# A change to a kernel

A Trainium2 kernel in raw Bass. Each change is traced through the code before it is run; then its result is given, and at the end why.

## The inputs

From the reference program:

~~~python
kernel_name = 'mk_rec_standalone_d1_rec_r8_d56f49'
~~~

The reference program's inputs, by name, type and shape:

~~~text
r_feature_vals: float32 [1024, 39]
r_feature_ids: int32 [1024, 39]
L0_rec_emb: float32 [125000, 16]
L0_rec_bias_emb: float32 [125000, 1]
L0_rec_cin_W0: float32 [200, 1521]
L0_rec_cin_b0: float32 [200]
L0_rec_cin_W1: float32 [200, 3900]
L0_rec_cin_b1: float32 [200]
L0_rec_cin_W2: float32 [200, 3900]
L0_rec_cin_b2: float32 [200]
L0_rec_dnn_W0: float32 [400, 624]
L0_rec_dnn_b0: float32 [400]
L0_rec_dnn_W1: float32 [400, 400]
L0_rec_dnn_b1: float32 [400]
L0_rec_fc_W: float32 [1, 800]
L0_rec_fc_b: float32 [1]
~~~

## The kernel

This version passes the check below. Parts that the changes do not touch are left out, as marked.

~~~python
from contextlib import ExitStack
import concourse.bass as bass
from concourse import mybir
P = 128
BATCH = 1024
FIELDS = 39
DIM = 16
VOCAB = 125000
EMB_COLS = DIM + 1
OUTS = 200
HID = 100
DNN = 400
TILES = BATCH // P
CHUNKS = TILES * DIM
SHIFTS = FIELDS // 2 + 1
PAIRS = SHIFTS * FIELDS
K_LAYER = [PAIRS, HID * FIELDS, HID * FIELDS]
KT = [-(-(k + 1) // P) for k in K_LAYER]
COL0 = [2 * OUTS * sum(KT[:n]) for n in range(3)]
QUARTER = 32
H_QUARTER = HID // 4
Q_COLS = QUARTER * KT[1]
GROUP = 4
DENSE_K = [FIELDS * DIM, DNN]
# ... lines 25 to 30 stand in the diff
ALU = mybir.AluOpType
ACT = mybir.ActivationFunctionType
AX_X = mybir.AxisListType.X
H_MAIN = 96
M_MAIN = 31
M_ALL = 60
XT_COLS = 64
ONE = FIELDS
BLOCK_M = 8
LAST_T = KT[1] - 1
SPARE = 24
L0_ROWS = 3 * FIELDS
L0_SLOTS = KT[0] + 1
ORDER = [("P", 0), ("D", 0), ("D", 1), ("P", 1), ("D", 2), ("D", 3), ("P", 2), ("D", 4), ("D", 5), ("P", 3),
         ("D", 6), ("D", 7), ("P", 4), ("D", 8), ("D", 9), ("P", 5), ("D", 10), ("D", 11)]
LAST = CHUNKS - 1
PRING, DRING, BANKS = 3, 4, 3
def layer_of(kind, g):
    return g // 2 if kind == "P" else 1 + g // 6
def tiles_of(kind, g):
    if kind == "P":
        return range(GROUP * (g % 2), min(GROUP * (g % 2) + GROUP, KT[0] if g < 2 else KT[1]))
    return range(2 * GROUP + GROUP * (g % 6), min(3 * GROUP + GROUP * (g % 6), KT[1]))
def present(i):
    if not isinstance(i, int):
# ... lines 56 to 62 stand in the diff
    first = {-1: 0, 0: 2, CHUNKS - 1: 6 * (CHUNKS - 1) - 2, CHUNKS: 6 * CHUNKS - 6}
    return first.get(i, 6 * i) + k
def d_num(i, d):
    if not isinstance(i, int):
# ... lines 67 to 76 left out
def rec_kernel(nc, x_store, vals, ids, table, w0_ab, w0_ba, w1, w2, d0, d0_b, d1, d1_b, fc_w, fc_b, out):
    with ExitStack() as ctx:
        def sb(name, shape, dt):
            return ctx.enter_context(nc.sbuf_tensor(name, shape, dt))
        def sem(name):
            return ctx.enter_context(nc.semaphore(name))
        W = sb("W", [P, 2 * OUTS * sum(KT)], F32R)
        xrep = sb("xrep", [P, 2, KT[1], P], F32)
        l0x = sb("l0x", [P, L0_SLOTS, P], F32)
        prod_p = sb("prod_p", [P, PRING, GROUP * P], F32)
# ... lines 87 to 90 left out
        raw = sb("raw", [P, FIELDS * EMB_COLS], F32)
        xin = sb("xin", [P, DIM, XT_COLS], F32)
        xt = sb("xt", [P, DIM, 2, QUARTER], F32)
        val = sb("val", [P, TILES * FIELDS], F32)
        idi = sb("idi", [P, TILES * FIELDS], I32)
        idx = sb("idx", [P, FIELDS], I32)
        fbias = sb("fbias", [P, TILES * FIELDS], F32)
        ident = sb("ident", [P, P], F32)
# ... lines 99 to 109 left out
        odd = [None, sb("odd1", [P, 3, OUTS], F32), sb("odd2", [P, 3, OUTS], F32)]
        idf = prod_p[:, 0, 0:TILES * FIELDS]
        neg = prod_p[:, 1, 0:TILES * FIELDS]
# ... lines 113 to 117 left out
        at = COL0[1] + DKT * 2 * DNN
# ... lines 119 to 131 left out
        D_PIECES = [(0, 3, D0_AT), (3, NK, D0_AT + 3 * DNN), (NK, NK + 2, 0), (NK + 2, DKT, 3 * BLOCK_M * P)]
# ... lines 133 to 135 left out
        dense_spent = acc_lo[:].rearrange("p n o -> p (n o)")[:, 0:DNN]
        acc = [ctx.enter_context(nc.psum_tensor(f"acc{n}", [P, 512], F32)) for n in range(3)]
        hrep = [ctx.enter_context(nc.psum_tensor(f"hrep{n + 1}", [P, 4, P], F32)) for n in range(2)]
        prod_d = [ctx.enter_context(nc.psum_tensor(f"prod_d{n}", [P, GROUP * P], F32)) for n in range(BANKS)]
# ... lines 140 to 146 stand in the diff
        dense_in = x_store.rearrange("a b -> (a b)").rearrange("(k r n) -> k r n", k=TILES, n=P)
        s_small = sem("small_loaded")
        s_fc = sem("fc_loaded")
        s_lin = [sem(f"weights_in_rows{n}") for n in range(3)]
        s_w = [sem(f"weights_loaded{n}") for n in range(3)]
        s_pad = sem("pads_set")
        s_wsum = sem("w0_summed")
# ... lines 154 to 160 stand in the diff
        s_idx = sem("idx_copied")
        s_gather = sem("rows_gathered")
# ... lines 163 to 169 stand in the diff
        s_prod_d = sem("d_products")
        s_hi_p = sem("p_high")
        s_hi_d = sem("d_high")
        s_lo_p = sem("p_low")
# ... lines 174 to 202 left out
        def weights(layer):
            return W[:, COL0[layer]:COL0[layer] + KT[layer] * 2 * OUTS].rearrange(
                "p (k two o) -> p k two o", two=2, o=OUTS)
        def raw_weights(layer, a, b):
            if layer == 0:
                return raw0[0][:, a:b, :]
            if a >= ODD:
# ... lines 210 to 254 stand in the diff
                for j in range(3):
                    x = field_rows(c, 0, M_ALL)
                    sp.dma_start(l0x[FIELDS * j:FIELDS * (j + 1), 0, :],
                                 bass.AP(tensor=x.tensor, offset=x.offset, ap=[[P, FIELDS], [1, P]])).then_inc(
                                     s_l0x, 16)
                    x = field_rows(c, KT[0] * j, FIELDS)
                    sp.dma_start(l0x[FIELDS * j:FIELDS * (j + 1), 1:L0_SLOTS, :],
                                 bass.AP(tensor=x.tensor, offset=x.offset,
                                         ap=[[P, FIELDS], [P, KT[0]], [1, P]])).then_inc(s_l0x, 16)
            def load_block(c, buf, e):
                n = min(BLOCK_M, M_MAIN - BLOCK_M * e)
                t0 = BLOCK_M * e
                sp.dma_start(xrep[0:H_MAIN, buf, t0:t0 + n, :].rearrange("p t n -> p (t n)"),
                             field_rows(c, t0, n).partition_broadcast(H_MAIN)).then_inc(s_xblk[e], 16)
                if e < 3:
                    sp.dma_start(xrep[H_MAIN:P, buf, t0:t0 + BLOCK_M, :].rearrange("p t n -> p (t n)"),
# ... lines 271 to 278 stand in the diff
                    waited()
                    load_layer0(i + 2)
                full = 2 in present(i)
                if full:
                    sp.wait_ge(s_prod_d, d_num(i, 7) + 1)
                    waited()
                load_block(i + 1, buf, 1)
                if full:
                    sp.wait_ge(s_prod_d, d_num(i, 9) + 1)
                    waited()
                load_block(i + 1, buf, 2)
                if full:
                    sp.wait_ge(s_prod_p, p_num(i, 5) + 1)
                    waited()
                load_block(i + 1, buf, 0)
                if full:
# ... lines 295 to 327 stand in the diff
            sp.dma_start(dense_bias[:, 0:DNN], d0_b.partition_broadcast(P)).then_inc(s_dbias, 16)
            sp.dma_start(dense_bias[:, DNN:2 * DNN], d1_b.partition_broadcast(P)).then_inc(s_dbias, 16)
            whole, rest = DENSE_K[0] // P, DENSE_K[0] % P
            def load_dense(tile):
                to = dx[tile].rearrange("p (t n) -> p t n", n=P)
# ... lines 333 to 338 stand in the diff
            for a, b, at in D_PIECES[0:2]:
                sp.dma_start(dense_raw(a, b, at), d0[:, a:b, :]).then_inc(s_draw[0], 16)
            sp.wait_ge(s_prod_p, p_num(LAST, 5) + 1)
            sp.wait_ge(s_prod_d, d_num(LAST, 11) + 1)
            for a, b, at in D_PIECES[2:4]:
                sp.dma_start(dense_raw(a, b, at), d1[:, a - NK:b - NK, :]).then_inc(s_draw[1], 16)
            sp.wait_ge(s_prod_p, p_num(CHUNKS, 5) + 1)
            sp.wait_ge(s_prod_d, d_num(CHUNKS, 11) + 1)
# ... lines 347 to 352 left out
        def _(pool):
            def waited():
                pool.sem_inc(s_mark, 1)
            def copy_idx(tile, nth):
                nc.gpsimd.tensor_copy(idx[:], idi[:, bass.ds(tile * FIELDS, FIELDS)]).then_inc(s_idx, 1)
                pool.wait_ge(s_idx, nth)
                waited()
            def gather(m):
                nc.gpsimd.indirect_dma_start(
                    out=raw[:, m * EMB_COLS:(m + 1) * EMB_COLS], out_offset=None, in_=table,
                    in_offset=bass.IndirectOffsetOnAxis(ap=idx[:, m:m + 1], axis=0)).then_inc(s_gather, 16)
            def scale(tile, reuse):
                pool.wait_ge(s_gather, tile * (16 * FIELDS) + 16 * FIELDS)
                waited()
                if reuse:
                    pool.wait_ge(s_xt, tile)
                    waited()
                rows = raw[:].rearrange("p (m d) -> p d m", d=EMB_COLS)
                v = val[:, bass.ds(tile * FIELDS, FIELDS)]
                more = M_ALL - FIELDS
                nc.gpsimd.tensor_tensor(xin[:, :, 0:FIELDS], rows[:, 0:DIM, :],
                                        v.unsqueeze(1).broadcast_to([P, DIM, FIELDS]), ALU.mult).then_inc(s_xin, 1)
                nc.gpsimd.tensor_tensor(xin[:, :, FIELDS:M_ALL], rows[:, 0:DIM, 0:more],
                                        v[:, 0:more].unsqueeze(1).broadcast_to([P, DIM, more]),
                                        ALU.mult).then_inc(s_xin, 1)
                nc.gpsimd.tensor_tensor(fbias[:, bass.ds(tile * FIELDS, FIELDS)], rows[:, DIM, :], v,
                                        ALU.mult).then_inc(s_xin, 1)
                pool.wait_ge(s_xin, 3 * tile + 3)
                waited()
# ... lines 382 to 388 stand in the diff
                elif k == 4:
                    pool.wait_ge(s_hrep[1], i * 2 - 1)
                if some(n - 2):
                    pool.wait_ge(s_lo_p, n - 2)
                a, count = tiles[0], len(tiles)
                to = prod_p[:, p_slot(i, k), 0:count * P].rearrange("p (t n) -> p t n", n=P)
# ... lines 395 to 400 left out
            def low(i, k):
                n, slot, cols = p_num(i, k), p_slot(i, k), len(tiles_of("P", k)) * P
                pool.wait_ge(s_hi_p, n + 1)
                nc.gpsimd.tensor_tensor(xlo_p[:, slot, 0:cols], prod_p[:, slot, 0:cols],
                                        xhi_p[:, slot, 0:cols].bitcast(F32), ALU.subtract).then_inc(s_lo_p, 1)
            def p_groups(i):
                return [g for kind, g in step_order(i) if kind == "P"]
            def step(i, par, ahead, rows=()):
                mine = p_groups(i)
                for at, k in enumerate(mine):
                    for m in rows[at * len(rows) // len(mine):(at + 1) * len(rows) // len(mine)]:
                        gather(m)
                    if at + 1 < len(mine):
                        product(i, par, mine[at + 1])
# ... lines 415 to 448 stand in the diff
            product(CHUNKS, 0, p_groups(CHUNKS)[0])
            step(CHUNKS, 0, None)
            pool.wait_ge(s_lo_p, p_num(CHUNKS, 5) + 1)
            nc.gpsimd.memset(prod_p[:, 0:2, DNN:GROUP * P], 0.0).then_inc(s_dpad, 1)
            def dense_weights_low(n):
                a, b, at = D_PIECES[n]
# ... lines 455 to 467 left out
        def _(pe):
# ... lines 469 to 471 left out
            def multiply(i, kind, g):
                layer, tiles = layer_of(kind, g), tiles_of(kind, g)
                c = i + 1 - layer
                if kind == "P":
                    pe.wait_ge(s_lo_p, p_num(i, g) + 1)
                    slot, hi_ring, lo_ring, done = p_slot(i, g), xhi_p, xlo_p, s_mm_p
                else:
                    pe.wait_ge(s_lo_d, d_num(i, g) + 1)
                    slot, hi_ring, lo_ring, done = d_slot(i, g), xhi_d, xlo_d, s_mm_d
# ... lines 481 to 488 stand in the diff
                    start, end = first and n == 0, last and t == tiles[-1]
                    if layer > 0 and t == LAST_T:
                        mm = pe.matmul(acc[layer][:, 0:2 * OUTS], hi, w, start=start, stop=end,
# ... lines 492 to 494 left out
                mm.then_inc(done, 1)
            def turn(l, c, i):
                pe.wait_ge(s_hbuf[l], c + 1)
                if not isinstance(c, int) or c > 0:
                    pe.wait_ge(s_prod_d, d_num(i, 5 + 6 * l) + 1)
                pe.transpose(hrep[l][:, 0, :], hbuf[l][:], ident[:]).then_inc(s_turn[l], 1)
            def step(i):
                layers = present(i)
                for kind, g in step_order(i):
                    multiply(i, kind, g)
                    if (kind, g) == ("P", 3) and 2 in layers and 0 in layers:
                        turn(0, i + 1, i)
                    if (kind, g) == ("D", 10) and 1 in layers:
                        turn(1, i, i)
                if layers == (0,) or layers == (0, 1):
# ... lines 510 to 517 stand in the diff
            with pe.Fori(2, LAST - 1) as i:
                step(i)
            step(LAST - 1)
            step(LAST)
            step(CHUNKS)
            def dense_first(tile):
                bank, s = acc[tile % 2], tile % 3
# ... lines 525 to 542 left out
            def dense_second(tile):
                bank, s = hrep[tile % 2][:].rearrange("p s n -> p (s n)"), tile % 2
# ... lines 545 to 563 left out
                    dense_turn(tile - 1)
            dense_turn(TILES - 1)
            dense_second(TILES - 2)
# ... lines 567 to 582 stand in the diff
                for to, src in zip(raw0, (lin_ab, lin_ba)):
                    for j in range(3):
                        n = min(KT[0], SHIFTS - KT[0] * j)
                        act.dma_start(to[FIELDS * j:FIELDS * (j + 1), 0:n, :],
# ... lines 587 to 621 stand in the diff
                    n, slot = p_num(i, g), p_slot(i, g)
                    act.wait_ge(s_prod_p, n + 1)
                    if some(n - (PRING - 1)):
                        act.wait_ge(s_mm_p, n - (PRING - 1))
                    nc.scalar.activation(xhi_p[:, slot, 0:cols], prod_p[:, slot, 0:cols], ACT.Copy).then_inc(s_hi_p, 1)
                else:
                    n, slot = d_num(i, g), d_slot(i, g)
                    act.wait_ge(s_prod_d, n + 1)
                    if some(n - (DRING - 1)):
                        act.wait_ge(s_mm_d, n - (DRING - 1))
                    nc.scalar.activation(xhi_d[:, slot, 0:cols], prod_d[d_bank(i, g)][:, 0:cols],
                                         ACT.Copy).then_inc(s_hi_d, 1)
# ... lines 634 to 662 left out
            def step(i):
                layers = present(i)
# ... lines 665 to 670 left out
                for kind, g in step_order(i):
                    if kind == "D":
                        high(i, kind, g)
                    elif g != p_groups[-1]:
# ... lines 675 to 680 stand in the diff
                        spread(1, i - 1, i - 1)
                    if (kind, g) == ("D", 4) and 0 in layers:
                        low_copy(0, i + 1, i)
# ... lines 684 to 705 left out
            def dense_weights_high(n):
                a, b, at = D_PIECES[n]
                act.wait_ge(s_draw[n // 2], 32)
                act.wait_ge(s_mm_p, p_num(LAST, 3) + 1)
                nc.scalar.activation(dense_w[:, a:b, 0, :], dense_raw(a, b, at), ACT.Copy).then_inc(s_dwhi, 1)
            def dense_high(tile):
                act.wait_ge(s_dx[tile], 32)
                if tile >= 3:
                    act.wait_ge(s_da, tile - 2)
# ... lines 715 to 732 stand in the diff
            step(LAST - 1)
            step(LAST)
            step(CHUNKS)
# ... lines 736 to 742 left out
            for tile in range(TILES):
# ... lines 744 to 746 left out
                nc.scalar.activation(dense_h[tile % 2][:, 0:DNN], acc[tile % 2][:, 0:DNN], ACT.Relu).then_inc(s_dh, 1)
                if tile + 3 < TILES:
                    dense_high(tile + 3)
                act.wait_ge(s_dt, tile + 1)
                if tile >= 2:
                    act.wait_ge(s_db, tile - 1)
# ... lines 753 to 786 stand in the diff
                    if layer > 0 and a == ODD:
                        nc.vector.tensor_tensor(lo[64:P, 2, :], hi[64:P, 2, :].bitcast(F32),
                                                hi[64:P, 2, :].bitcast(F32), ALU.subtract)
                        nc.vector.tensor_tensor(lo[0:64, 2, :], src[0:64, 2, :], hi[0:64, 2, :].bitcast(F32),
                                                ALU.subtract)
                        src, hi, lo = src[:, 0:2, :], hi[:, 0:2, :], lo[:, 0:2, :]
                    nc.vector.tensor_tensor(lo, src, hi.bitcast(F32), ALU.subtract).then_inc(s_wlo, 1)
            def product(i, par, d):
                n, layer, tiles = d_num(i, d), layer_of("D", d), tiles_of("D", d)
# ... lines 796 to 802 stand in the diff
                to = prod_d[d_bank(i, d)][:, 0:count * P].rearrange("p (t n) -> p t n", n=P)
                if d % 6 == 5:
                    h = hrep[layer - 1][:, 1:1 + count, :]
# ... lines 806 to 808 left out
                nc.vector.tensor_tensor(to, h, xrep[:, (par + layer - 1) % 2, a:a + count, :],
                                        ALU.mult).then_inc(s_prod_d, 1)
            def low(i, d):
                n, slot, bank = d_num(i, d), d_slot(i, d), prod_d[d_bank(i, d)]
                count = len(tiles_of("D", d))
# ... lines 814 to 821 left out
            def evacuate(layer, c):
# ... lines 823 to 827 left out
                nc.vector.scalar_tensor_tensor(
                    out=spent[:, 0:n], in0=acc[layer][:, o:o + n], scalar=0.0, in1=fcw[:, f:f + n],
                    op0=ALU.max, op1=ALU.mult,
                    accum_out=part[:, bass.ds(c + layer * CHUNKS, 1)]).then_inc(s_dot[layer], 1)
            def d_groups(i):
                return [g for kind, g in step_order(i) if kind == "D"]
            def step(i, par, ahead):
                layers, mine = present(i), d_groups(i)
                for at, d in enumerate(mine):
                    if at + 2 < len(mine):
                        product(i, par, mine[at + 2])
# ... lines 839 to 844 stand in the diff
                        evacuate(0, i + 1)
                    if d == 9 and 1 in layers:
                        evacuate(1, i)
                if layers == (0, 1):
# ... lines 849 to 870 stand in the diff
            evacuate(2, LAST - 1)
            product(CHUNKS, 0, d_groups(CHUNKS)[0])
            product(CHUNKS, 0, d_groups(CHUNKS)[1])
# ... lines 874 to 876 left out
            def dense_first_sum(tile):
                bank = acc[tile % 2][:, 0:DNN]
                dve.wait_ge(s_da, tile + 1)
                nc.vector.tensor_tensor(bank, bank, dense_bias[:, 0:DNN], ALU.add).then_inc(s_dasum, 1)
# ... lines 881 to 884 left out
            def dense_dot(tile):
                bank = hrep[tile % 2][:].rearrange("p s n -> p (s n)")[:, 0:DNN]
# ... lines 887 to 924 left out
        full = np.zeros((tiles * P, rows.shape[1]), np.float32)
# ... lines 926 to 935 left out
        used = H_QUARTER * FIELDS
        full = np.zeros((4, Q_COLS, OUTS), np.float32)
        full[:, :used] = a[f"L0_rec_cin_W{n}"].T.reshape(4, used, OUTS)
        full[0, used] = a[f"L0_rec_cin_b{n}"]
# ... lines 940 to 965 left out
~~~

## The check

Each version is built for the chip and then run in the instruction-level simulator with its race detector on. The run must end, and the outputs must be finite and agree with the reference within bounds. A version can fail by a data race, a semaphore race, a deadlock, NaN or inf, wrong values, a read of memory that it has not written, or a refusal by the build. The simulator fills memory that was never written with NaN and refuses most reads of bytes that still belong to an earlier tile.

## Change 1, to the kernel above

~~~diff
--- before.py
+++ after.py
@@ -25,6 +25,7 @@
 ROWS = [[P] * k for k in KT] + [[min(P, k - t) for t in range(0, k, P)] for k in DENSE_K]
 FIRST, SECOND = 3, 4
 DKT = len(ROWS[FIRST]) + len(ROWS[SECOND])
+EARLY = 4
 F32 = mybir.dt.float32
 F32R = mybir.dt.float32r
 I32 = mybir.dt.int32
@@ -56,7 +57,10 @@
         return (0, 1, 2)
     return tuple(n for n in range(3) if 0 <= i + 1 - n <= LAST)
 def step_order(i):
-    return [g for g in ORDER if layer_of(*g) in present(i)]
+    order = [g for g in ORDER if layer_of(*g) in present(i)]
+    if isinstance(i, int) and i == 0:
+        order.sort(key=lambda g: layer_of(*g))
+    return order
 def p_num(i, k):
     if not isinstance(i, int):
         return i * 6 + k
@@ -140,7 +144,6 @@
         def dram(name, shape):
             return nc.dram_tensor(name, shape, F32, kind="Internal").ap()
         xs = dram("xs", (CHUNKS, M_ALL, P))
-        xe = dram("xe", (CHUNKS, QUARTER, 6, P))
         lin_ab = dram("lin_ab", (KT[0] * P, OUTS))
         lin_ba = dram("lin_ba", (KT[0] * P, OUTS))
         lin = [None, dram("lin1", (HID * FIELDS, OUTS)), dram("lin2", (HID * FIELDS, OUTS))]
@@ -154,7 +157,12 @@
         s_whi = sem("weights_high")
         s_wlo = sem("weights_low")
         s_ident = sem("ident_set")
-        s_one = sem("ones_stored")
+        s_ids_in = sem("ids_loaded")
+        s_xt0 = sem("first_inputs_turned")
+        s_x0 = sem("first_inputs_stored")
+        s_pairs = sem("first_pairs_laid_out")
+        s_pt = sem("first_pairs_turned")
+        s_l0c = sem("first_layer0_inputs")
         s_ids = sem("ids_step")
         s_mark = sem("pool_waited")
         s_mark_sp = sem("sync_waited")
@@ -163,7 +171,7 @@
         s_xin = sem("inputs_scaled")
         s_xt = sem("inputs_turned")
         s_xs = sem("inputs_stored")
-        s_xe = sem("input_extras_stored")
+        s_din = sem("dense_inputs_stored")
         s_l0x = sem("layer0_inputs_loaded")
         s_xblk = [sem(f"input_block{n}_loaded") for n in range(4)]
         s_prod_p = sem("p_products")
@@ -210,45 +218,74 @@
                 return odd[layer][:, a - ODD:b - ODD, :]
             return weights(layer)[:, a:b, 1, :].bitcast(F32)
         ODD = KT[1] - 3
-        PIECES = [[(0, KT[0])]] + 2 * [[(0, 8), (8, 16), (16, ODD), (ODD, KT[1])]]
+        BLOCK_SEM = [32, 32, 32, 64]
+        PIECES = [[(0, KT[0])]] + 2 * [[(8, 16), (0, 8), (16, ODD), (ODD, KT[1])]]
         W_DONE = [1, 5, 9]
         LIN_DMAS = [2, 8, 8]
-        W_DMAS = [7, 17, 17]
+        W_DMAS = [7, 13, 13]
+        W2_AT = {3: 0, 4: 1, 5: 2, 6: 3}
+        W2_NEEDED = {("D", 6): 6, ("P", 4): 7, ("D", 8): 8, ("D", 11): 9}
+        def pairs(c):
+            return xrep[:, 1, :, :].rearrange("p t n -> p (t n)")[
+                :, c * L0_SLOTS * L0_ROWS:(c + 1) * L0_SLOTS * L0_ROWS].rearrange("p (s r) -> p s r", r=L0_ROWS)
+        def rows_of_weights(engine, layer, src):
+            used = H_QUARTER * FIELDS
+            full = used // QUARTER
+            for q in range(4):
+                rows = lin[layer][used * q:used * (q + 1), :]
+                engine.dma_start(rows[0:full * QUARTER, :].rearrange("(t s) o -> s t o", s=QUARTER),
+                                 src[QUARTER * q:QUARTER * (q + 1), 0:full, :]).then_inc(s_lin[layer], 16)
+                engine.dma_start(rows[full * QUARTER:used, :],
+                                 src[QUARTER * q:QUARTER * q + used - full * QUARTER, full, :]).then_inc(
+                                     s_lin[layer], 16)
+        def load_weights(engine, layer, src):
+            engine.wait_ge(s_lin[layer], 16 * LIN_DMAS[layer])
+            to, rest = raw_weights(layer, 0, ODD), odd[layer]
+            rows = lin[layer].rearrange("(h m) o -> h m o", m=FIELDS)
+            s = s_w[layer]
+            engine.dma_start(to[0:H_MAIN, :, :], rows[0:H_MAIN, 0:ODD, :]).then_inc(s, 16)
+            engine.dma_start(rest[0:H_MAIN, 0:2, :], rows[0:H_MAIN, ODD:LAST_T, :]).then_inc(s, 16)
+            for e in range(3):
+                engine.dma_start(to[H_MAIN:P, BLOCK_M * e:BLOCK_M * (e + 1), :],
+                                 rows[QUARTER * e:QUARTER * (e + 1), M_MAIN:FIELDS, :]).then_inc(s, 16)
+            for i in range(4):
+                engine.dma_start(to[H_MAIN + i:P:4, SPARE:ODD, :],
+                                 rows[H_MAIN + i, 0:QUARTER, :].rearrange("(j t) o -> j t o", t=4)).then_inc(s, 16)
+            engine.dma_start(rest[H_MAIN:P - 4, 0, :],
+                             rows[H_MAIN:HID, QUARTER:FIELDS, :].rearrange("i j o -> j i o")).then_inc(s, 16)
+            bias = H_QUARTER * FIELDS
+            engine.dma_start(rest[P - 4:P - 3, 0, :],
+                             src[bias % QUARTER:bias % QUARTER + 1, bias // QUARTER, :]).then_inc(s, 16)
+            engine.dma_start(rest[H_MAIN:P, 1, :], rows[64:H_MAIN, LAST_T, :]).then_inc(s, 16)
+            engine.dma_start(rest[:, 2, :],
+                             rows[0:64, LAST_T, :].unsqueeze(0).broadcast_to([2, 64, OUTS])).then_inc(s, 16)
         @block.sync
         def _(sp):
             def waited():
                 sp.sem_inc(s_mark_sp, 1)
-            sp.dma_start(idi[:], ids.rearrange("(p t) m -> p (t m)", p=P)).then_inc(s_small, 16)
+            sp.dma_start(idi[:], ids.rearrange("(p t) m -> p (t m)", p=P)).then_inc(s_ids_in, 16)
             sp.dma_start(val[:], vals.rearrange("(p t) m -> p (t m)", p=P)).then_inc(s_small, 16)
+            rows_of_weights(sp, 1, w1)
             sp.dma_start(fcw[:], fc_w.partition_broadcast(P)).then_inc(s_fc, 16)
             sp.dma_start(fcb[:], fc_b.partition_broadcast(P)).then_inc(s_fc, 16)
             sp.wait_ge(s_pad, 1)
-            sp.dma_start(xe[:, QUARTER - 4:QUARTER, 4, :],
-                         prod_p[:, 2, :].rearrange("p (r n) -> p r n", n=P)).then_inc(s_one, 16)
+            load_weights(sp, 1, w1)
+            def store_rows(first, at, count, done):
+                for q in range(4):
+                    for j, n in ((0, QUARTER), (1, M_ALL - QUARTER)):
+                        sp.dma_start(
+                            xs[bass.ds(first + at, count), QUARTER * j:QUARTER * j + n,
+                               QUARTER * q:QUARTER * (q + 1)].rearrange("d c b -> c d b"),
+                            xt[QUARTER * q:QUARTER * q + n, at:at + count, j, :]).then_inc(done, 16)
             def store_inputs(tile):
                 sp.wait_ge(s_xt, tile + 1)
                 waited()
-                for q in range(4):
-                    for j, n in ((0, QUARTER), (1, M_ALL - QUARTER)):
-                        sp.dma_start(
-                            xs[bass.ds(tile * DIM, DIM), QUARTER * j:QUARTER * j + n,
-                               QUARTER * q:QUARTER * (q + 1)].rearrange("d c b -> c d b"),
-                            xt[QUARTER * q:QUARTER * q + n, :, j, :]).then_inc(s_xs, 16)
-            def spread_inputs(tile):
+                store_rows(tile * DIM, 0, DIM, s_xs)
+            def store_dense_inputs(tile):
                 sp.wait_ge(s_xs, tile * 128 + 128)
                 waited()
-                to = xe[bass.ds(tile * DIM, DIM), :, :, :]
-                rows = xs[bass.ds(tile * DIM, DIM), :, :]
-                for i in range(4):
-                    sp.dma_start(to[:, i:QUARTER:4, 0:4, :].rearrange("d j t n -> d j (t n)"),
-                                 rows[:, 0:QUARTER, :].rearrange("d (j t) n -> d j (t n)", t=4)).then_inc(s_xe, 16)
-                    sp.dma_start(to[:, i:QUARTER - 4:4, 4, :],
-                                 rows[:, QUARTER:FIELDS, :]).then_inc(s_xe, 16)
-                sp.dma_start(to[:, :, 5, :], rows[:, LAST_T, :].unsqueeze(1).broadcast_to(
-                    [DIM, QUARTER, P])).then_inc(s_xe, 16)
                 sp.dma_start(dense_in[bass.ds(tile, 1), :, :].rearrange("k (d m) n -> (k d) m n", m=FIELDS),
-                             rows[:, 0:FIELDS, :]).then_inc(s_xe, 16)
-            XE_DMAS = 10
+                             xs[bass.ds(tile * DIM, DIM), 0:FIELDS, :]).then_inc(s_din, 16)
             def field_rows(c, at, count):
                 return xs[bass.ds(c, 1), at:at + count, :].rearrange("c m n -> (c m n)")
             def load_layer0(c):
@@ -271,8 +308,16 @@
                                  field_rows(c, M_MAIN, BLOCK_M).partition_broadcast(QUARTER)).then_inc(
                                      s_xblk[e], 16)
                 else:
-                    sp.dma_start(xrep[H_MAIN:P, buf, SPARE:SPARE + 6, :],
-                                 xe[bass.ds(c, 1), :, :, :].squeeze(0)).then_inc(s_xblk[e], 16)
+                    x = field_rows(c, 0, M_ALL)
+                    sp.dma_start(xrep[H_MAIN:P, buf, SPARE:SPARE + 4, :].rearrange("p t n -> p (t n)"),
+                                 bass.AP(tensor=x.tensor, offset=x.offset,
+                                         ap=[[4 * P, 8], [0, 4], [1, 4 * P]])).then_inc(s_xblk[e], 16)
+                    x = field_rows(c, QUARTER, M_ALL - QUARTER)
+                    sp.dma_start(xrep[H_MAIN:P - 4, buf, SPARE + 4, :],
+                                 bass.AP(tensor=x.tensor, offset=x.offset,
+                                         ap=[[P, 7], [0, 4], [1, P]])).then_inc(s_xblk[e], 16)
+                    sp.dma_start(xrep[H_MAIN:P, buf, SPARE + 5, :],
+                                 field_rows(c, LAST_T, 1).partition_broadcast(QUARTER)).then_inc(s_xblk[e], 16)
             def step(i, buf):
                 if not isinstance(i, int) or i + 2 <= LAST:
                     sp.wait_ge(s_prod_p, p_num(i, 1) + 1)
@@ -295,33 +340,29 @@
                     sp.wait_ge(s_prod_d, d_num(i, 11) + 1)
                     waited()
                 load_block(i + 1, buf, 3)
-            store_inputs(0)
-            sp.wait_ge(s_xs, 128)
-            load_layer0(0)
+            sp.wait_ge(s_xt0, 1)
+            store_rows(0, 0, EARLY, s_x0)
+            sp.wait_ge(s_x0, 128)
             sp.wait_ge(s_wlo, W_DONE[0])
-            for e in (1, 2, 0):
+            for e in (1, 2, 0, 3):
                 load_block(0, 0, e)
-            spread_inputs(0)
-            sp.wait_ge(s_prod_p, p_num(-1, 1) + 1)
-            load_layer0(1)
-            sp.wait_ge(s_one, 16)
-            sp.wait_ge(s_xe, 16 * XE_DMAS)
-            load_block(0, 0, 3)
-            for e in (1, 2, 0, 3):
-                sp.wait_ge(s_xblk[e], 32)
-                load_block(1, 1, e)
+            sp.wait_ge(s_pt, 4)
             sp.wait_ge(s_prod_p, p_num(0, 1) + 1)
             load_layer0(2)
+            for e in (1, 2, 0, 3):
+                sp.wait_ge(s_xblk[e], BLOCK_SEM[e])
+                load_block(1, 1, e)
+            load_weights(sp, 2, w2)
+            sp.wait_ge(s_xt, 1)
+            store_rows(0, EARLY, DIM - EARLY, s_xs)
+            store_dense_inputs(0)
             step(1, 0)
             with sp.Fori(0, TILES - 1) as k:
                 for j in range(DIM):
-                    if j == 9:
+                    if j == 10:
                         store_inputs(k + 1)
-                    if j == 10:
-                        spread_inputs(k + 1)
-                    if j == 12:
-                        sp.wait_ge(s_xe, (k + 2) * (16 * XE_DMAS))
-                        waited()
+                    if j == 11:
+                        store_dense_inputs(k + 1)
                     step(k * DIM + (j + 2), (j + 1) % 2)
             for i in range(2 + DIM * (TILES - 1), LAST):
                 step(i, (i + 1) % 2)
@@ -333,6 +374,7 @@
                 sp.dma_start(to[:, 0:whole, :],
                              dense_in[tile, 0:whole * P, :].rearrange("(t p) n -> p t n", p=P)).then_inc(s_dx[tile], 16)
                 sp.dma_start(to[0:rest, whole, :], dense_in[tile, whole * P:DENSE_K[0], :]).then_inc(s_dx[tile], 16)
+            sp.wait_ge(s_din, 16 * TILES)
             load_dense(0)
             load_dense(1)
             sp.wait_ge(s_prod_d, d_num(LAST, 9) + 1)
@@ -382,7 +424,10 @@
             def product(i, par, k):
                 n, layer, tiles = p_num(i, k), layer_of("P", k), tiles_of("P", k)
                 if k == 0:
-                    pool.wait_ge(s_l0x, (i + 2) * 96)
+                    if isinstance(i, int) and i < 1:
+                        pool.wait_ge(s_l0c, (i + 2) * 2)
+                    else:
+                        pool.wait_ge(s_l0x, i * 96)
                 elif k == 2:
                     pool.wait_ge(s_hrep[0], (i + 1) * 2 - 1)
                     pool.wait_ge(s_xblk[0], (i + 1) * 32)
@@ -415,34 +460,36 @@
                     elif ahead is not None:
                         product(i + 1, 1 - par, ahead)
                     low(i, k)
-            FREE_AT = 7
+            FREE_AT = 8
+            COUNTS = [2] * 5 + [3] * 9 + [2]
+            BEFORE = sum(COUNTS[0:DIM - 1 - FREE_AT])
             def gathers(j):
-                for m in range(FIELDS):
-                    if m * (DIM - 1) // FIELDS == (j - FREE_AT - 1) % DIM:
+                n = (j - FREE_AT - 1) % DIM
+                if j != FREE_AT:
+                    for m in range(sum(COUNTS[0:n]), sum(COUNTS[0:n + 1])):
                         gather(m)
             nc.gpsimd.memset(ident[:], 0.0).then_inc(s_ident, 1)
             pool.wait_ge(s_ident, 1)
             nc.gpsimd.affine_select(out=ident[:], in_=ident[:], compare_op=ALU.not_equal, fill=1.0, base=0,
                                     pattern=[[-1, P]], channel_multiplier=1).then_inc(s_ident, 1)
             pool.wait_ge(s_ids, 4)
-            copy_idx(0, 1)
             for m in range(FIELDS):
                 gather(m)
-            pool.wait_ge(s_pad, 1)
-            scale(0, False)
-            copy_idx(1, 2)
+            pool.wait_ge(s_ids, 8)
+            pool.wait_ge(s_gather, 16 * FIELDS)
+            copy_idx(1, 1)
+            pool.wait_ge(s_xin, 3)
+            gather(0)
             product(-1, 1, 0)
             step(-1, 1, 0)
-            pool.wait_ge(s_one, 16)
-            early = [m for m in range(FIELDS) if m * (DIM - 1) // FIELDS < DIM - 1 - FREE_AT]
-            step(0, 0, 0, early[0:12])
-            step(1, 1, 0, early[12:])
+            step(0, 0, 0, range(1, 10))
+            step(1, 1, 0, range(10, BEFORE))
             with pool.Fori(0, TILES - 1) as k:
                 for j in range(DIM):
                     gathers(j)
                     if j == FREE_AT:
                         scale(k + 1, True)
-                        copy_idx((k + 2) % TILES, k + 3)
+                        copy_idx((k + 2) % TILES, k + 2)
                     step(k * DIM + (j + 2), j % 2, 0)
             for i in range(2 + DIM * (TILES - 1), CHUNKS):
                 step(i, i % 2, p_groups(i + 1)[0] if i < LAST else None)
@@ -481,8 +528,10 @@
                 first, last = (kind, g) in (("P", 0), ("D", 0), ("D", 6)), (kind, g) in (("P", 1), ("P", 3), ("D", 11))
                 if first and some(c):
                     pe.wait_ge((s_hbuf[0], s_hbuf[1], s_dot[2])[layer], c)
-                if first and isinstance(i, int) and c == 0:
+                if first and layer < 2 and isinstance(i, int) and c == 0:
                     pe.wait_ge(s_wlo, W_DONE[layer])
+                if layer == 2 and isinstance(i, int) and i == 1 and (kind, g) in W2_NEEDED:
+                    pe.wait_ge(s_wlo, W2_NEEDED[(kind, g)])
                 for n, t in enumerate(tiles):
                     w = W[:, COL0[layer] + t * 2 * OUTS:COL0[layer] + (t + 1) * 2 * OUTS]
                     hi, lo = hi_ring[:, slot, n * P:(n + 1) * P], lo_ring[:, slot, n * P:(n + 1) * P]
@@ -510,8 +559,16 @@
                     turn(0, i + 1, i)
                 if layers == (0, 1):
                     turn(1, i, i)
+            def first_inputs(c, banks):
+                pe.wait_ge(s_pairs, 2 * c + 2)
+                for n in range(L0_SLOTS):
+                    t = pe.transpose(banks[n // 4][0:L0_ROWS, n % 4 * P:(n % 4 + 1) * P], pairs(c)[:, n, :], ident[:])
+                    if n % 4 == 3:
+                        t.then_inc(s_pt, 1)
             pe.wait_ge(s_ident, 2)
             pe.wait_ge(s_pad, 1)
+            first_inputs(0, (prod_d[0], prod_d[1]))
+            first_inputs(1, (prod_d[2], acc[2]))
             step(-1)
             step(0)
             step(1)
@@ -567,16 +624,6 @@
             dense_second(TILES - 1)
         @block.scalar
         def _(act):
-            def rows_of_weights(layer, src):
-                used = H_QUARTER * FIELDS
-                full = used // QUARTER
-                for q in range(4):
-                    rows = lin[layer][used * q:used * (q + 1), :]
-                    act.dma_start(rows[0:full * QUARTER, :].rearrange("(t s) o -> s t o", s=QUARTER),
-                                  src[QUARTER * q:QUARTER * (q + 1), 0:full, :]).then_inc(s_lin[layer], 16)
-                    act.dma_start(rows[full * QUARTER:used, :],
-                                  src[QUARTER * q:QUARTER * q + used - full * QUARTER, full, :]).then_inc(
-                                      s_lin[layer], 16)
             def load_layer0_weights():
                 act.wait_ge(s_lin[0], 16 * LIN_DMAS[0])
                 act.wait_ge(s_pad, 1)
@@ -587,35 +634,13 @@
                                       src[KT[0] * FIELDS * j:KT[0] * FIELDS * j + n * FIELDS, :].rearrange(
                                           "(t a) o -> a t o", a=FIELDS)).then_inc(s_w[0], 16)
                 act.dma_start(raw0[0][L0_ROWS:L0_ROWS + 1, 0, :], lin_ab[PAIRS:PAIRS + 1, :]).then_inc(s_w[0], 16)
-            def load_weights(layer, src):
-                act.wait_ge(s_lin[layer], 16 * LIN_DMAS[layer])
-                to, rest = raw_weights(layer, 0, ODD), odd[layer]
-                rows = lin[layer].rearrange("(h m) o -> h m o", m=FIELDS)
-                s = s_w[layer]
-                act.dma_start(to[0:H_MAIN, :, :], rows[0:H_MAIN, 0:ODD, :]).then_inc(s, 16)
-                act.dma_start(rest[0:H_MAIN, 0:2, :], rows[0:H_MAIN, ODD:LAST_T, :]).then_inc(s, 16)
-                for e in range(3):
-                    act.dma_start(to[H_MAIN:P, BLOCK_M * e:BLOCK_M * (e + 1), :],
-                                  rows[QUARTER * e:QUARTER * (e + 1), M_MAIN:FIELDS, :]).then_inc(s, 16)
-                for i in range(4):
-                    act.dma_start(to[H_MAIN + i:P:4, SPARE:ODD, :],
-                                  rows[H_MAIN + i, 0:QUARTER, :].rearrange("(j t) o -> j t o", t=4)).then_inc(s, 16)
-                    act.dma_start(rest[H_MAIN + i:P - 4:4, 0, :],
-                                  rows[H_MAIN + i, QUARTER:FIELDS, :]).then_inc(s, 16)
-                bias = H_QUARTER * FIELDS
-                act.dma_start(rest[P - 4:P - 3, 0, :],
-                              src[bias % QUARTER:bias % QUARTER + 1, bias // QUARTER, :]).then_inc(s, 16)
-                act.dma_start(rest[H_MAIN:P, 1, :], rows[64:H_MAIN, LAST_T, :]).then_inc(s, 16)
-                for half in range(2):
-                    act.dma_start(rest[64 * half:64 * half + 64, 2, :], rows[0:64, LAST_T, :]).then_inc(s, 16)
-            def split_weights(layer):
+            def split_weights(layer, n):
+                a, b = PIECES[layer][n]
                 if layer == 0:
                     act.wait_ge(s_wsum, 1)
                 else:
                     act.wait_ge(s_w[layer], 16 * W_DMAS[layer])
-                for a, b in PIECES[layer]:
-                    nc.scalar.activation(weights(layer)[:, a:b, 0, :], raw_weights(layer, a, b),
-                                         ACT.Copy).then_inc(s_whi, 1)
+                nc.scalar.activation(weights(layer)[:, a:b, 0, :], raw_weights(layer, a, b), ACT.Copy).then_inc(s_whi, 1)
             def high(i, kind, g):
                 cols = len(tiles_of(kind, g)) * P
                 if kind == "P":
@@ -675,6 +700,10 @@
                         high(i, kind, g + 1)
                     elif 1 in layers and 2 in present(i + 1) and present(i + 1) != (2,):
                         high(i + 1, kind, 0 if 0 in present(i + 1) else 2)
+                    elif layers == (0,):
+                        high(i + 1, kind, 0)
+                    if isinstance(i, int) and i == 1 and kind == "D" and g in W2_AT:
+                        split_weights(2, W2_AT[g])
                     if (kind, g) == ("D", 2) and 1 in layers and not (isinstance(i, int) and i < 2):
                         low_copy(2, i - 2, i - 1)
                     if (kind, g) == ("D", 3) and 1 in layers and inner:
@@ -715,18 +744,14 @@
                 nc.scalar.activation(dx_hi[tile % 3], dx[tile], ACT.Copy).then_inc(s_dxhi, 1)
             act.dma_start(lin_ab.rearrange("(t p) o -> p t o", p=P), w0_ab).then_inc(s_lin[0], 16)
             act.dma_start(lin_ba.rearrange("(t p) o -> p t o", p=P), w0_ba).then_inc(s_lin[0], 16)
-            rows_of_weights(1, w1)
             load_layer0_weights()
-            load_weights(1, w1)
-            rows_of_weights(2, w2)
-            split_weights(0)
-            load_weights(2, w2)
+            split_weights(0, 0)
+            for n in range(len(PIECES[1])):
+                split_weights(1, n)
+            rows_of_weights(act, 2, w2)
             high(-1, "P", 0)
             step(-1)
-            split_weights(1)
-            high(0, "P", 0)
             step(0)
-            split_weights(2)
             step(1)
             with act.Fori(2, LAST - 1) as i:
                 step(i)
@@ -753,34 +778,68 @@
                 nc.scalar.activation(dh_hi[tile % 2], prod_d[tile % 2][:], ACT.Copy).then_inc(s_dhhi, 1)
         @block.vector
         def _(dve):
-            dve.wait_ge(s_small, 32)
-            nc.vector.tensor_copy(idf, idi[:]).then_inc(s_ids, 1)
-            dve.wait_ge(s_ids, 1)
-            nc.vector.tensor_scalar(neg, idf, 0.0, float(VOCAB), ALU.is_lt, ALU.mult).then_inc(s_ids, 1)
-            dve.wait_ge(s_ids, 2)
-            nc.vector.tensor_tensor(idf, idf, neg, ALU.add).then_inc(s_ids, 1)
-            dve.wait_ge(s_ids, 3)
-            nc.vector.tensor_scalar(idi[:], idf, 0.0, float(VOCAB - 1), ALU.max, ALU.min).then_inc(s_ids, 1)
+            def table_rows(cols, to, nth):
+                f, n = idf[:, cols], neg[:, cols]
+                if nth > 0:
+                    dve.wait_ge(s_ids, nth)
+                nc.vector.tensor_copy(f, idi[:, cols]).then_inc(s_ids, 1)
+                dve.wait_ge(s_ids, nth + 1)
+                nc.vector.tensor_scalar(n, f, 0.0, float(VOCAB), ALU.is_lt, ALU.mult).then_inc(s_ids, 1)
+                dve.wait_ge(s_ids, nth + 2)
+                nc.vector.tensor_tensor(f, f, n, ALU.add).then_inc(s_ids, 1)
+                dve.wait_ge(s_ids, nth + 3)
+                nc.vector.tensor_scalar(to, f, 0.0, float(VOCAB - 1), ALU.max, ALU.min).then_inc(s_ids, 1)
+            dve.wait_ge(s_ids_in, 16)
+            table_rows(slice(0, FIELDS), idx[:], 0)
+            table_rows(slice(0, TILES * FIELDS), idi[:], 4)
             for n in range(2):
                 nc.vector.memset(raw0[n], 0.0)
             for layer in (1, 2):
                 nc.vector.memset(odd[layer][H_MAIN:P, 0, :], 0.0)
             for buf in range(2):
-                nc.vector.memset(xrep[H_MAIN:P, buf, LAST_T, :], 1.0)
-            assert 2 * KT[0] * OUTS <= LAST_T * P
+                for t in (SPARE + 4, LAST_T):
+                    nc.vector.memset(xrep[H_MAIN:P, buf, t, :], 1.0)
+            assert 2 * KT[0] * OUTS <= (SPARE + 4) * P
             for l in range(2):
                 nc.vector.memset(hrep[l][H_MAIN:P, 1, :], 1.0)
             nc.vector.memset(l0x[H_MAIN:P, :, :], 1.0)
-            nc.vector.memset(xin[:, :, M_ALL:XT_COLS], 0.0)
-            nc.vector.memset(prod_p[:, 2, :], 1.0).then_inc(s_pad, 1)
-            def turn_inputs(tile, reuse):
+            nc.vector.memset(xin[:, :, M_ALL:XT_COLS], 0.0).then_inc(s_pad, 1)
+            def first_scale():
+                dve.wait_ge(s_small, 16)
+                dve.wait_ge(s_gather, 16 * FIELDS)
+                rows = raw[:].rearrange("p (m d) -> p d m", d=EMB_COLS)
+                v, more = val[:, 0:FIELDS], M_ALL - FIELDS
+                nc.vector.tensor_tensor(xin[:, :, 0:FIELDS], rows[:, 0:DIM, :],
+                                        v.unsqueeze(1).broadcast_to([P, DIM, FIELDS]), ALU.mult).then_inc(s_xin, 1)
+                nc.vector.tensor_tensor(xin[:, :, FIELDS:M_ALL], rows[:, 0:DIM, 0:more],
+                                        v[:, 0:more].unsqueeze(1).broadcast_to([P, DIM, more]),
+                                        ALU.mult).then_inc(s_xin, 1)
+                nc.vector.tensor_tensor(fbias[:, 0:FIELDS], rows[:, DIM, :], v, ALU.mult).then_inc(s_xin, 1)
+            def turn(a, b, done):
+                nc.vector.transpose(xt[:, a:b, :, :].rearrange("p d j s -> p (d j) s"),
+                                    xin[:, a:b, :].rearrange("p d (j s) -> p (d j) s", s=QUARTER)).then_inc(done, 1)
+            def turn_inputs(tile):
                 dve.wait_ge(s_xin, tile * 3 + 3)
-                if reuse:
-                    dve.wait_ge(s_xs, tile * 128)
-                nc.vector.transpose(xt[:].rearrange("p d j s -> p (d j) s"),
-                                    xin[:].rearrange("p d (j s) -> p (d j) s", s=QUARTER)).then_inc(s_xt, 1)
-            def split_weights(layer):
-                for n, (a, b) in enumerate(PIECES[layer]):
+                dve.wait_ge(s_xs, tile * 128)
+                turn(0, DIM, s_xt)
+            def lay_out_pairs(c):
+                to = pairs(c).rearrange("p s (j a) -> p s j a", a=FIELDS)
+                x = xin[:, c, 0:M_ALL]
+                nc.vector.tensor_copy(to[:, 0, :, :], x[:, 0:FIELDS].unsqueeze(1).broadcast_to(
+                    [P, 3, FIELDS])).then_inc(s_pairs, 1)
+                nc.vector.tensor_copy(to[:, 1:L0_SLOTS, :, :], bass.AP(
+                    tensor=x.tensor, offset=x.offset,
+                    ap=[x.ap[0], [1, KT[0]], [KT[0], 3], [1, FIELDS]])).then_inc(s_pairs, 1)
+            def first_layer0(c, banks):
+                if c > 0:
+                    dve.wait_ge(s_prod_p, 2 * c)
+                for n, bank in enumerate(banks):
+                    dve.wait_ge(s_pt, 2 * c + n + 1)
+                    nc.vector.tensor_copy(l0x[0:L0_ROWS, 4 * n:4 * n + 4, :].rearrange("p s n -> p (s n)"),
+                                          bank[0:L0_ROWS, :]).then_inc(s_l0c, 1)
+            def split_weights(layer, pieces):
+                for n in pieces:
+                    a, b = PIECES[layer][n]
                     done = W_DONE[layer] - len(PIECES[layer]) + n + 1
                     dve.wait_ge(s_whi, done)
                     src, hi, lo = raw_weights(layer, a, b), weights(layer)[:, a:b, 0, :], weights(layer)[:, a:b, 1, :]
@@ -796,7 +855,7 @@
                 if d % 6 == 0:
                     dve.wait_ge(s_hrep[layer - 1], (i + 2 - layer) * 2)
                 if d in (0, 2, 4):
-                    dve.wait_ge(s_xblk[1 + d // 2], (i + 1) * 32)
+                    dve.wait_ge(s_xblk[1 + d // 2], (i + 1) * BLOCK_SEM[1 + d // 2])
                 if some(n - (BANKS - 1)):
                     dve.wait_ge(s_lo_d, n - (BANKS - 1))
                 a, count = tiles[0], len(tiles)
@@ -839,6 +898,8 @@
                     elif at + 2 - len(mine) < len(ahead):
                         product(i + 1, 1 - par, ahead[at + 2 - len(mine)])
                     low(i, d)
+                    if isinstance(i, int) and i == 1 and d in W2_AT:
+                        split_weights(2, [W2_AT[d]])
                     if d == 3 and 1 in layers and not (isinstance(i, int) and i < 2):
                         evacuate(2, i - 2)
                     if d == 5 and 0 in layers:
@@ -849,22 +910,28 @@
                     evacuate(1, i)
             dve.wait_ge(s_w[0], 16 * W_DMAS[0])
             nc.vector.tensor_tensor(raw0[0], raw0[0], raw0[1], ALU.add).then_inc(s_wsum, 1)
-            split_weights(0)
-            turn_inputs(0, False)
+            split_weights(0, [0])
+            split_weights(1, range(len(PIECES[1])))
+            first_scale()
+            dve.wait_ge(s_xin, 2)
+            lay_out_pairs(0)
+            turn(0, EARLY, s_xt0)
+            lay_out_pairs(1)
+            first_layer0(0, (prod_d[0], prod_d[1]))
+            turn(EARLY, DIM, s_xt)
+            first_layer0(1, (prod_d[2], acc[2]))
             dve.wait_ge(s_fc, 32)
             evacuate(0, 0)
-            split_weights(1)
             product(0, 0, 0)
             product(0, 0, 1)
             step(0, 0, [])
-            split_weights(2)
             product(1, 1, 0)
             product(1, 1, 1)
             step(1, 1, [0, 1])
             with dve.Fori(0, TILES - 1) as k:
                 for j in range(DIM):
-                    if j == 8:
-                        turn_inputs(k + 1, True)
+                    if j == 9:
+                        turn_inputs(k + 1)
                     step(k * DIM + (j + 2), j % 2, [0, 1])
             for i in range(2 + DIM * (TILES - 1), CHUNKS):
                 step(i, i % 2, d_groups(i + 1)[0:2] if i < LAST else [])
~~~

### Trace

1. Hunks in order.
- Constants: `EARLY = 4`. `step_order(0)` is sorted by layer.
- `xe` is removed. Semaphores `s_one` and `s_xe` go. `s_ids_in`, `s_xt0`, `s_x0`, `s_pairs`, `s_pt`, `s_l0c` and `s_din` arrive.
- `PIECES`, `W_DMAS` and `BLOCK_SEM` change. `pairs(c)` views `xrep[:, 1]`. Weight loading moves mostly to SP.
- SP: `store_rows` is split at chunk 4, spare blocks load straight from `xs`, the start is reordered, and the loop stores sit at j = 10 and 11.
- Pool: `s_l0c` gates i < 1, `FREE_AT = 8`, `COUNTS`, and the first scale is removed.
- PE: `first_inputs` writes prod_d[0..2] and acc[2]; `W2_NEEDED` is added.
- ACT: per-piece splits, plus `high(i + 1, kind, 0)` when layers == (0,).
- DVE: `table_rows`, ones memsets, `first_scale`, pairs, `first_layer0`, and layer-2 splits inside step 1.

2. Numbers: KT = [7, 31, 31], L0_SLOTS = 8, L0_ROWS = 117, LAST_T = 30, ODD = 28. `pairs(1)` ends at column 2·936 = 1872 of 3968, below the ones at t = 28 (column 3584).

3. Row ids. `table_rows(0:39, idx, 0)` raises `s_ids` to 4, and Pool gathers after `wait_ge(s_ids, 4)`. The second call waits 4 before reusing idf and neg, and reaches 8. Pool waits 8 and `s_gather` 624 before `copy_idx(1, 1)` overwrites idx. Pool's first product writes prod_p slot 0 (idf) after 8 as well. Ordered.

4. Could Pool's early `gather(0)` overwrite raw while DVE scales it? `pool.wait_ge(s_xin, 3)` stands before it, and DVE raises 3 only with the fbias product. Pool's own increments of `s_xin` come later, so DVE's wait for 2 has one source. Closed.

5. Gather counts. COUNTS sums to 10 + 27 + 2 = 39. BEFORE = sum of the first 7 = 16, which matches `gather(0)`, range(1, 10) and range(10, 16). In the loop, j = 0..7 gives n = 7..14, rows 16..38; j = 8 issues none and scales, needing (k+1)·624 + 624. j = 9..15 gives n = 0..6 for the next tile. `copy_idx` nth is 1, then k+2 = 2 up to 8. Exact.

6. Pairs content. Slot 0 is fields 0..38 three times. Slot 1+t, row 39j+a, is field t + 7j + a, maximum 6 + 14 + 38 = 58 < 60. `load_layer0` puts field 7j + a + t at partition 39j+a, slot 1+t. These are equal. `dve.wait_ge(s_xin, 2)` covers both writes of xin.

7. PE transposes [128, 117] into [117, 128], four per 2 KiB bank, with the increment on n % 4 == 3. The Trainium skill's TensorE page says matmuls complete in program order, so that increment covers the earlier three. DVE waits 1, 2, 3, 4 for prod_d[0], prod_d[1], prod_d[2], acc[2], so no bank is read while PE writes it. Clearing bits does not clear data. The next PE use of acc[2] is D6 at i = 1, after `s_lo_d` and `s_wlo` 6, both later on DVE than its read. DVE products reuse prod_d after DVE's own copies, behind the wait for `s_hrep[0]` 2, which follows `evacuate(0, 0)`. Closed.

8. l0x. `first_layer0(0)` gives `s_l0c` 2, which product(-1) takes. `first_layer0(1)` waits `s_prod_p` 2 = p_num(-1,1)+1, so chunk 0 is consumed. product(0,·,0) waits 4. SP loads chunk 2 after `s_prod_p` 4, and product(1) waits `s_l0x` 96. Row 117 keeps the memset 1.0.

9. Can the start deadlock? SP issues w1 rows, waits `s_pad`, and loads w1 before `s_xt0`. DVE's layer-1 splits need `s_whi` 2..5, which ACT gives once `s_w[1]` is 208; 1+1+3+4+1+1+1+1 = 13 DMAs agrees. Then DVE scales and turns. ACT's new `high(0, "P", 0)` inside step(-1) needs Pool's product(0), which needs `s_l0c` 4, which needs `s_prod_p` 2 and `s_pt` 4. DVE reaches those before `evacuate(0, 0)`. Pool's product of P1 needs no ACT work, and its low(-1, 0) needs only ACT's earlier `high(-1, "P", 0)`. No cycle.

10. Sorted order at i = 0: P0 P1 D0 D1 D2 D3 P2 D4 D5 P3. ACT takes high(P2) before high(D0). P2 is number 4 and needs `s_mm_p` 2, given by step(-1), plus `s_hrep[0]` from chunk 0. Pool's P2 wait on `s_xblk[0]` 32 meets DMAs SP issued before its `s_pt` wait. P and D numbering inside each kind is unchanged.

11. Spare slots. Partition 96+4j+i, slots 24..27, gets fields 4j..4j+3 from `[[512, 8], [0, 4], [1, 512]]`, and the weights use `H_MAIN + i:P:4`. Slot 28 gets field 32+j on 96..123, and the weights use `"i j o -> j i o"`. Partitions 124..127 keep 1.0 from the memset ordered by `s_pad`. Block 3 issues four DMAs = 64, as `BLOCK_SEM[3]` says.

12. These DMAs pair a destination [32, 512] with a source [8, 4, 512], [28, 128] with [7, 4, 128], [28, 200] with [7, 4, 200], and [128, 200] with [2, 64, 200]. Is that refused? Element counts and flat order agree, and the SBUF side steps partitions only in dim 0, as the Trainium skill's DMA page demands. Whether the builder wants equal shapes is not visible; this remains a small risk.

13. Buffer lifetimes. raw0 is finished at `s_wlo` 1, before the buffer-0 loads. pairs in buffer 1 are finished at `s_pt` 4, before `load_block(1, 1, e)`. xt: SP waits `s_x0` 128 before storing the rest, and DVE's turn of tile 1 waits `s_xs` 128, so both reads precede it. Pool's rescale of xin waits `s_xt` 1, after `turn(0, EARLY)` on the same DVE.

14. xs readers. Before `store_dense_inputs(0)` only chunks 0, 1 and 2 are read, all below EARLY = 4. In the loop step j loads layer-0 chunk 16k+j+4, so `load_layer0` first reads tile k+1 at j = 12. At j = 11 SP waits `s_xs` 128(k+2). For the last tile, k = 6, that is 1024. Dense loads wait `s_din` 128 = 8·16.

15. Layer-2 splits at i = 1. Pieces (8,16), (0,8), (16,28), (28,31) give counts 6..9. D6 and D7 use tiles 8..15 (6), P4 and P5 use 0..7 (7), D8..D10 use 16..27 (8), D11 uses 28..30 (9). ACT converts after high of D3..D6, and DVE splits after low of the same groups. ACT waits `s_w[2]`, whose loads SP issues before `step(1, 0)` and without needing any step-1 product. product(D6) stands before low(D4), so high(D6) can run. No cycle.

16. `s_small` now reaches 16 and its printed wait is 16. Other waits in left-out lines cannot be seen.

17. Weighing: no data, count or cycle fault was found. The riskiest new access is the transposed layer-0 input borrowing prod_d, acc[2] and xrep buffer 1, closed by `dve.wait_ge(s_pt, 2 * c + n + 1)` and `sp.wait_ge(s_pt, 4)`. The residual doubt is builder acceptance of the split source shapes. The forecast is a pass.

Verdict before the run: it passes the check (chance of passing: 80 in 100).

### Result

The version passed the check. It also gave the right result on a Trainium2 chip.

## Why change 1 passed

A near version failed with a semaphore race:

~~~text
SemaphoreRace: Pool (I-2020) waits for semaphore $129 input_block0_loaded >= 32, which can be met by SP (I-94) (incremented it to 16), SP (I-95) (incremented it to 32) and also by SP (I-105) (incremented it to 48), SP (I-106) (incremented it to 64): on hardware the wait may pass after either.
~~~

From that version to this one:

~~~diff
--- before.py
+++ after.py
@@ -348,14 +348,13 @@
                 load_block(0, 0, e)
             sp.wait_ge(s_pt, 4)
-            for e in (1, 2, 0, 3):
-                load_block(1, 1, e)
             sp.wait_ge(s_prod_p, p_num(0, 1) + 1)
             load_layer0(2)
+            for e in (1, 2, 0, 3):
+                sp.wait_ge(s_xblk[e], BLOCK_SEM[e])
+                load_block(1, 1, e)
             load_weights(sp, 2, w2)
             sp.wait_ge(s_xt, 1)
             store_rows(0, EARLY, DIM - EARLY, s_xs)
             store_dense_inputs(0)
-            for e in range(4):
-                sp.wait_ge(s_xblk[e], BLOCK_SEM[e])
             step(1, 0)
             with sp.Fori(0, TILES - 1) as k:
@@ -782,4 +781,6 @@
             def table_rows(cols, to, nth):
                 f, n = idf[:, cols], neg[:, cols]
+                if nth > 0:
+                    dve.wait_ge(s_ids, nth)
                 nc.vector.tensor_copy(f, idi[:, cols]).then_inc(s_ids, 1)
                 dve.wait_ge(s_ids, nth + 1)
@@ -791,5 +792,5 @@
             dve.wait_ge(s_ids_in, 16)
             table_rows(slice(0, FIELDS), idx[:], 0)
-            table_rows(slice(FIELDS, TILES * FIELDS), idi[:, FIELDS:TILES * FIELDS], 4)
+            table_rows(slice(0, TILES * FIELDS), idi[:], 4)
             for n in range(2):
                 nc.vector.memset(raw0[n], 0.0)
~~~

The easiest place to break is the start of SP, where two blocks in flight can share one semaphore. `load_block(0, 0, e)` and `load_block(1, 1, e)` both increment `s_xblk[e]`. For e = 0, each adds 2·16 = 32, and Pool's P2 product at i = 0 waits for 32.

The near version issued `load_block(1, 1, e)` right after `sp.wait_ge(s_pt, 4)`, with nothing waiting for the first load. The message names that pair: I-94 and I-95 bring 16 and 32, I-105 and I-106 bring 48 and 64. The Trainium skill's DMA page states the rule: with two DMAs in flight on one semaphore, early engine completions of the later one can fill the earlier one's count. Pool could then read buffer 0 before it has landed.

Here `sp.wait_ge(s_xblk[e], BLOCK_SEM[e])` stands directly before each `load_block(1, 1, e)`. `BLOCK_SEM` holds 32, 32, 32 and 64, the full first-block counts with four DMAs for e = 3. The kernel before the change was protected by `sp.wait_ge(s_xblk[e], 32)` in the same place. The near version's later waits, before `step(1, 0)`, came too late for this pair.

The trace in hindsight. The forecast was right. Steps 8 to 11 and 13 carry most of the start-up argument. None of them quotes `sp.wait_ge(s_xblk[e], BLOCK_SEM[e])` as the guard on the shared semaphore: step 10 notes only that the first DMAs were issued, step 11 only counts 64, and step 13 orders `raw0`, the pairs buffer, `xt` and `xin`, but not one block's load against the next on the same semaphore. The near version's fault therefore went unexamined, and the trace's reasons about SP's block loads would have fitted that version too. The result settles step 12's doubt: the build accepts the split source shapes. Step 16 left other `s_small` waits open, in left-out lines; the pass shows no fault there.

To carry over. When start-up DMAs are reordered, list every semaphore that two successive loads share and on which some wait asks for the first load's count alone, and find the wait, on any engine, for the first load's full count that is ordered before the second is issued; ordering the buffers alone need not close this.
